# Retiming of the score-maximum pass in causal attention, and of the waits around the output mix in the slot layer

A Trainium2 kernel in raw Bass, reviewed for correctness before it was run.

## The reference

~~~python
import numpy as np
import jax
import jax.numpy as jnp
def _softmax(x, axis=-1):
    return jax.nn.softmax(x, axis=axis)
def _gelu(x):
    return jax.nn.gelu(x, approximate=True)
def _silu(x):
    return jax.nn.silu(x)
def _sigmoid(x):
    return jax.nn.sigmoid(x)
def _layernorm(x, axis=-1, eps=1e-05):
    m = jnp.mean(x, axis=axis, keepdims=True)
    v = jnp.var(x, axis=axis, keepdims=True)
    return (x - m) / jnp.sqrt(v + eps)
def _scatter_add(tgt, idx, src, axis=0):
    return tgt.at[idx].add(src)
def _segment_sum(src, seg, n):
    return jax.ops.segment_sum(src, seg, n)
kernel_name = 'mk_seq_preln_d2_jaxref_r8_9247a7'
def setup_inputs(seed: int=0):
    np.random.seed(seed)
    _w = jnp.asarray
    def _L0_attn_setup():
        import jax, jax.numpy as jnp
        import numpy as np
        import math
        EMBED_DIM = 128
        NUM_HEADS = 16
        HEAD_DIM = EMBED_DIM // NUM_HEADS
        def alibi_slopes(num_heads: int) -> np.ndarray:
            def slopes_pow2(n):
                start = 2.0 ** (-2.0 ** (-(math.log2(n) - 3)))
                return [start * start ** i for i in range(n)]
            if math.log2(num_heads).is_integer():
                return np.array(slopes_pow2(num_heads), dtype=np.float32)
            closest = 2 ** math.floor(math.log2(num_heads))
            extra = slopes_pow2(2 * closest)[closest:]
            return np.array(slopes_pow2(closest) + extra[:num_heads - closest], dtype=np.float32)
        key = jax.random.key(seed)
        ks = jax.random.split(key, 9)
        B, S, E = (2, 256, EMBED_DIM)
        scale = 1.0 / math.sqrt(E)
        x = jax.random.normal(ks[0], (B, S, E), dtype=jnp.float32)
        Wq = jax.random.normal(ks[1], (E, E), dtype=jnp.float32) * scale
        Wk = jax.random.normal(ks[2], (E, E), dtype=jnp.float32) * scale
        Wv = jax.random.normal(ks[3], (E, E), dtype=jnp.float32) * scale
        Wo = jax.random.normal(ks[4], (E, E), dtype=jnp.float32) * scale
        bq = jax.random.normal(ks[5], (E,), dtype=jnp.float32) * 0.01
        bk = jax.random.normal(ks[6], (E,), dtype=jnp.float32) * 0.01
        bv = jax.random.normal(ks[7], (E,), dtype=jnp.float32) * 0.01
        bo = jax.random.normal(ks[8], (E,), dtype=jnp.float32) * 0.01
        return {'x': x, 'Wq': Wq, 'bq': bq, 'Wk': Wk, 'bk': bk, 'Wv': Wv, 'bv': bv, 'Wo': Wo, 'bo': bo}
    _L0_attn_in = _L0_attn_setup()
    def _L0_ffn_setup():
        import jax, jax.numpy as jnp
        import numpy as np
        EMBED = 128
        D_FF = 4 * EMBED
        N_EXPERTS = 8
        TOP_K = 2
        B, S = (2, 128)
        key = jax.random.key(seed)
        ks = jax.random.split(key, 10)
        sc_d = 1.0 / np.sqrt(EMBED)
        sc_h = 1.0 / np.sqrt(D_FF)
        return {'inputs': jax.random.normal(ks[0], (B, S, EMBED), jnp.float32), 'rw1': jax.random.normal(ks[1], (EMBED, D_FF), jnp.float32) * sc_d, 'rb1': jnp.zeros((D_FF,), jnp.float32), 'rw2': jax.random.normal(ks[2], (D_FF, N_EXPERTS), jnp.float32) * sc_h, 'rb2': jnp.zeros((N_EXPERTS,), jnp.float32), 'W1': jax.random.normal(ks[3], (N_EXPERTS, EMBED, D_FF), jnp.float32) * sc_d, 'b1': jnp.zeros((N_EXPERTS, D_FF), jnp.float32), 'W2': jax.random.normal(ks[4], (N_EXPERTS, D_FF, EMBED), jnp.float32) * sc_h, 'b2': jnp.zeros((N_EXPERTS, EMBED), jnp.float32)}
    _L0_ffn_in = _L0_ffn_setup()
    def _L1_attn_setup():
        import jax, jax.numpy as jnp
        import numpy as np
        B, N, DIM, H, DH = (2, 256, 128, 16, 64)
        INNER = H * DH
        EPS = 1e-12
        MAX_LOG_SCALE = np.log(1.0 / 0.01)
        key = jax.random.key(seed)
        k1, k2, k3, k4 = jax.random.split(key, 4)
        x = jax.random.normal(k1, (B, N, DIM), dtype=jnp.float32)
        w_qkv = jax.random.normal(k2, (DIM, 3 * INNER), dtype=jnp.float32) * DIM ** (-0.5)
        w_out = jax.random.normal(k3, (INNER, DIM), dtype=jnp.float32) * INNER ** (-0.5)
        b_out = jax.random.normal(k4, (DIM,), dtype=jnp.float32) * 0.01
        logit_scale = jnp.full((H, 1, 1), jnp.log(10.0), dtype=jnp.float32)
        return {'x': x, 'w_qkv': w_qkv, 'w_out': w_out, 'b_out': b_out, 'logit_scale': logit_scale}
    _L1_attn_in = _L1_attn_setup()
    def _L1_ffn_setup():
        import jax, jax.numpy as jnp
        import numpy as np
        T, Z, D_DIM = (8, 256, 128)
        N_EXP, P_SLOT, H = (64, 32, 128)
        LN_EPS = 1e-05
        key = jax.random.key(seed)
        k = jax.random.split(key, 5)
        s = 0.02
        return {'x': jax.random.normal(k[0], (T, Z, D_DIM), dtype=jnp.float32), 'phi_w': jax.random.normal(k[1], (N_EXP * P_SLOT, D_DIM), dtype=jnp.float32) * s, 'phi_b': jax.random.normal(k[2], (N_EXP * P_SLOT,), dtype=jnp.float32) * s, 'expert_w': jax.random.normal(k[3], (N_EXP, D_DIM, H), dtype=jnp.float32) * s, 'expert_b': jax.random.normal(k[4], (N_EXP, H), dtype=jnp.float32) * s}
    _L1_ffn_in = _L1_ffn_setup()
    _d = {'L0_attn_x': _L0_attn_in['x'], 'L0_attn_Wq': _L0_attn_in['Wq'], 'L0_attn_bq': _L0_attn_in['bq'], 'L0_attn_Wk': _L0_attn_in['Wk'], 'L0_attn_bk': _L0_attn_in['bk'], 'L0_attn_Wv': _L0_attn_in['Wv'], 'L0_attn_bv': _L0_attn_in['bv'], 'L0_attn_Wo': _L0_attn_in['Wo'], 'L0_attn_bo': _L0_attn_in['bo'], 'L0_ffn_rw1': _L0_ffn_in['rw1'], 'L0_ffn_rb1': _L0_ffn_in['rb1'], 'L0_ffn_rw2': _L0_ffn_in['rw2'], 'L0_ffn_rb2': _L0_ffn_in['rb2'], 'L0_ffn_W1': _L0_ffn_in['W1'], 'L0_ffn_b1': _L0_ffn_in['b1'], 'L0_ffn_W2': _L0_ffn_in['W2'], 'L0_ffn_b2': _L0_ffn_in['b2'], 'L1_attn_w_qkv': _L1_attn_in['w_qkv'], 'L1_attn_w_out': _L1_attn_in['w_out'], 'L1_attn_b_out': _L1_attn_in['b_out'], 'L1_attn_logit_scale': _L1_attn_in['logit_scale'], 'L1_ffn_phi_w': _L1_ffn_in['phi_w'], 'L1_ffn_phi_b': _L1_ffn_in['phi_b'], 'L1_ffn_expert_w': _L1_ffn_in['expert_w'], 'L1_ffn_expert_b': _L1_ffn_in['expert_b']}
    _x0 = _d['L0_attn_x']
    _d['L0_attn_x'] = jax.random.normal(jax.random.fold_in(jax.random.key(seed), 1), (16, 512, 128), dtype=_x0.dtype)
    del _x0
    return _d
def reference(L0_attn_x, L0_attn_Wq, L0_attn_bq, L0_attn_Wk, L0_attn_bk, L0_attn_Wv, L0_attn_bv, L0_attn_Wo, L0_attn_bo, L0_ffn_rw1, L0_ffn_rb1, L0_ffn_rw2, L0_ffn_rb2, L0_ffn_W1, L0_ffn_b1, L0_ffn_W2, L0_ffn_b2, L1_attn_w_qkv, L1_attn_w_out, L1_attn_b_out, L1_attn_logit_scale, L1_ffn_phi_w, L1_ffn_phi_b, L1_ffn_expert_w, L1_ffn_expert_b):
    def _L0_attn_ref(x, Wq, bq, Wk, bk, Wv, bv, Wo, bo):
        import jax, jax.numpy as jnp
        import numpy as np
        import math
        EMBED_DIM = 128
        NUM_HEADS = 16
        HEAD_DIM = EMBED_DIM // NUM_HEADS
        def alibi_slopes(num_heads: int) -> np.ndarray:
            def slopes_pow2(n):
                start = 2.0 ** (-2.0 ** (-(math.log2(n) - 3)))
                return [start * start ** i for i in range(n)]
            if math.log2(num_heads).is_integer():
                return np.array(slopes_pow2(num_heads), dtype=np.float32)
            closest = 2 ** math.floor(math.log2(num_heads))
            extra = slopes_pow2(2 * closest)[closest:]
            return np.array(slopes_pow2(closest) + extra[:num_heads - closest], dtype=np.float32)
        B, S, E = x.shape
        H, D = (NUM_HEADS, HEAD_DIM)
        q = (x @ Wq.T + bq).reshape(B, S, H, D).transpose(0, 2, 1, 3)
        k = (x @ Wk.T + bk).reshape(B, S, H, D).transpose(0, 2, 1, 3)
        v = (x @ Wv.T + bv).reshape(B, S, H, D).transpose(0, 2, 1, 3)
        slopes = jnp.asarray(alibi_slopes(H))
        pos = jnp.arange(S, dtype=jnp.float32)
        rel = jnp.abs(pos[None, :] - pos[:, None])
        bias = -slopes[:, None, None] * rel[None, :, :]
        scores = jnp.einsum('bhqd,bhkd->bhqk', q, k) / math.sqrt(D)
        scores = scores + bias[None]
        causal = jnp.tril(jnp.ones((S, S), dtype=bool))
        scores = jnp.where(causal[None, None], scores, -jnp.inf)
        probs = jax.nn.softmax(scores, axis=-1)
        out = jnp.einsum('bhqk,bhkd->bhqd', probs, v)
        out = out.transpose(0, 2, 1, 3).reshape(B, S, E)
        return out @ Wo.T + bo
    def _L0_ffn_ref(inputs, rw1, rb1, rw2, rb2, W1, b1, W2, b2):
        import jax, jax.numpy as jnp
        import numpy as np
        EMBED = 128
        D_FF = 4 * EMBED
        N_EXPERTS = 8
        TOP_K = 2
        B, S = (2, 128)
        Bb, Ss, D = inputs.shape
        T = Bb * Ss
        xf = inputs.reshape(T, D)
        score = jax.nn.relu(xf @ rw1 + rb1) @ rw2 + rb2
        _, topi = jax.lax.top_k(score, TOP_K)
        mask = jnp.zeros(score.shape, bool).at[jnp.arange(T)[:, None], topi].set(True)
        gate = jax.nn.softmax(jnp.where(mask, score, -jnp.inf), axis=-1)
        out = jnp.zeros_like(xf)
        for e in range(N_EXPERTS):
            h = jax.nn.relu(xf @ W1[e] + b1[e])
            y = h @ W2[e] + b2[e]
            out = out + gate[:, e:e + 1] * y
        return out.reshape(Bb, Ss, D)
    def _L1_attn_ref(x, w_qkv, w_out, b_out, logit_scale):
        import jax, jax.numpy as jnp
        import numpy as np
        B, N, DIM, H, DH = (2, 256, 128, 16, 64)
        INNER = H * DH
        EPS = 1e-12
        MAX_LOG_SCALE = np.log(1.0 / 0.01)
        b, n, dim = x.shape
        h = logit_scale.shape[0]
        qkv = x @ w_qkv
        q, k, v = jnp.split(qkv, 3, axis=-1)
        split_heads = lambda t: t.reshape(b, n, h, -1).transpose(0, 2, 1, 3)
        q, k, v = (split_heads(q), split_heads(k), split_heads(v))
        qn = q / jnp.maximum(jnp.linalg.norm(q, axis=-1, keepdims=True), EPS)
        kn = k / jnp.maximum(jnp.linalg.norm(k, axis=-1, keepdims=True), EPS)
        scale = jnp.exp(jnp.minimum(logit_scale, MAX_LOG_SCALE))
        cos_dots = jnp.einsum('bhid,bhjd->bhij', qn, kn) * scale
        attn = jax.nn.softmax(cos_dots, axis=-1)
        out = jnp.einsum('bhij,bhjd->bhid', attn, v)
        out = out.transpose(0, 2, 1, 3).reshape(b, n, -1)
        return out @ w_out + b_out
    def _L1_ffn_ref(x, phi_w, phi_b, expert_w, expert_b):
        import jax, jax.numpy as jnp
        import numpy as np
        T, Z, D_DIM = (8, 256, 128)
        N_EXP, P_SLOT, H = (64, 32, 128)
        LN_EPS = 1e-05
        t, z, d = x.shape
        n = expert_w.shape[0]
        p = phi_w.shape[0] // n
        logits = (jnp.einsum('tzd,ed->tze', x, phi_w) + phi_b).reshape(t, z, n, p)
        D = jax.nn.softmax(logits, axis=3)
        C = jax.nn.softmax(logits, axis=2)
        X_tilde = jnp.einsum('tznp,tzd->npd', D, x)
        X_tilde = jnp.clip(X_tilde, -33000.0, 65000.0)
        mu = jnp.mean(X_tilde, axis=-1, keepdims=True)
        var = jnp.mean(jnp.square(X_tilde - mu), axis=-1, keepdims=True)
        X_tilde = (X_tilde - mu) * jax.lax.rsqrt(var + LN_EPS)
        X_tilde = jnp.tanh(X_tilde)
        Y_tilde = jnp.einsum('npd,ndH->npH', X_tilde, expert_w) + expert_b[:, None, :]
        Y = jnp.einsum('tznp,npH->tzH', C, Y_tilde)
        return Y
    x = L0_attn_x
    x = x + _L0_attn_ref(_layernorm(x, axis=-1), L0_attn_Wq, L0_attn_bq, L0_attn_Wk, L0_attn_bk, L0_attn_Wv, L0_attn_bv, L0_attn_Wo, L0_attn_bo)
    x = x + _L0_ffn_ref(_layernorm(x, axis=-1), L0_ffn_rw1, L0_ffn_rb1, L0_ffn_rw2, L0_ffn_rb2, L0_ffn_W1, L0_ffn_b1, L0_ffn_W2, L0_ffn_b2)
    x = x + _L1_attn_ref(_layernorm(x, axis=-1), L1_attn_w_qkv, L1_attn_w_out, L1_attn_b_out, L1_attn_logit_scale)
    x = x + _L1_ffn_ref(_layernorm(x, axis=-1), L1_ffn_phi_w, L1_ffn_phi_b, L1_ffn_expert_w, L1_ffn_expert_b)
    return x
_drawn_inputs = setup_inputs
def setup_inputs(seed=0):
    import zlib
    import numpy as np
    out = dict(_drawn_inputs(seed))
    spreads = {'L0_ffn_rb1': (0.0, 0.1),
     'L0_ffn_rb2': (0.0, 0.1),
     'L0_ffn_b1': (0.0, 0.1),
     'L0_ffn_b2': (0.0, 0.1),
     'L1_attn_logit_scale': (2.3025851249694824, 0.2)}
    factors = {'L0_attn_bq': 4.44,
     'L0_attn_bk': 64.0,
     'L1_attn_b_out': 3.485,
     'L1_ffn_phi_w': 3.264,
     'L1_ffn_phi_b': 30.311}
    for name, (base, spread) in spreads.items():
        noise = np.random.default_rng([zlib.crc32(name.encode()), seed]).standard_normal(out[name].shape)
        drawn = base * np.exp(spread * noise) if base else spread * noise
        out[name] = jnp.asarray(drawn.astype(out[name].dtype))
    for name, factor in factors.items():
        out[name] = (out[name] * factor).astype(out[name].dtype)
    return out
~~~

## The kernel before

This version passed the check below.

Parts that the change does not touch are left out, as marked.

~~~python
import math
from contextlib import ExitStack
import concourse.bass as bass
from concourse import mybir
ALU = mybir.AluOpType
ACT = mybir.ActivationFunctionType
AX = mybir.AxisListType
F32 = mybir.dt.float32
BF16 = mybir.dt.bfloat16
F16 = mybir.dt.float16
F32R = mybir.dt.float32r
P = 128
D = 128
BATCHES = 16
SEQ = 512
TILES = SEQ // P
HEADS = 16
LN_EPS = 1e-5
HD = D // HEADS
PARTS_Q = (0, 0, 0, 1, 1, 2)
PARTS_K = (0, 1, 2, 0, 1, 0)
ROW_ALIBI = len(PARTS_Q) * HD
ROW_MAX = ROW_ALIBI + 3
ROWS = ROW_MAX + 2
ST_AT = {0: 0, 1: 512, 3: 896, 2: 1024}
ST_COLS = 1280
VW = HD + 1
GROUP = 4
GROUPS = HEADS // GROUP
GW = P // GROUP
REPLICAS = len(PARTS_Q) + len(PARTS_K)
WEIGHT_LOADS = 11 + 1 + 4
MAX_HEADS = range(3, 12)
MAX_UNITS = [(qt, h, max(1, 4 // (qt + 1))) for qt in range(TILES) for h in range(0, HEADS, max(1, 4 // (qt + 1)))]
def order_of_work(after, front, back, first):
    units = iter(range(len(MAX_UNITS)))
    spread = sum(len(steps_of_head(h)) for h in MAX_HEADS)
    steps, taken = 0, 0
    work = []
    for h in range(HEADS):
        between = []
        if h == 0 and back:
            between.append(("values", 0))
        if h == 1 and back and not first:
            between.append(("turn_out", 0))
        if h == 2 and back and not first:
            between.append(("project", 0))
        if h == 12 and front:
            between.append(("turn_shifts", 0))
        if h == 13 and after:
            between.append(("turn_rows", 0))
        if h == 14 and after:
            between.append(("queries_keys", 0))
        for n, step in enumerate(steps_of_head(h)):
            if back:
                work.append(step)
            if n == 0:
                work += between
            if front and h in MAX_HEADS:
                steps += 1
                upto = steps * len(MAX_UNITS) // spread
                work += [("max", next(units)) for _ in range(upto - taken)]
                taken = upto
        if back and h % GROUP == 2 and h > GROUP:
            work.append(("turn", h // GROUP - 1))
        if h == MAX_HEADS[-1]:
            work += [("shifts", 0)] * front + [("rows", 0)] * after
    if back:
        work += [("attend", (GROUPS - 1, kt)) for kt in range(TILES)] + [("turn", GROUPS - 1)]
    return work
def steps_of_head(h):
    attends = [("attend", (h // GROUP - 1, kt)) for kt in range(TILES)] if h % GROUP == 0 and h else []
    return [("scores", h), *attends[:2], ("second_scores", h), *attends[2:], ("last_scores", h)]
def above_zero(eng, sem, value):
    if not isinstance(value, int) or value > 0:
        eng.wait_ge(sem, value)
class Memory:
    def __init__(self, nc, ctx):
        self.nc, self.ctx, self.sems = nc, ctx, []
        ctx.callback(self.give_back_semaphores)
    def sb(self, name, shape, dt=F32):
        return self.ctx.enter_context(self.nc.sbuf_tensor(name, shape, dt))
    def ps(self, name, shape, dt=F32):
        return self.ctx.enter_context(self.nc.psum_tensor(name, shape, dt))
    def sem(self, name):
        self.sems.append(self.nc.alloc_semaphore(name))
        return self.sems[-1]
    def give_back_semaphores(self):
        if self.sems:
            self.nc.clear_and_free_semaphores(self.sems)
            self.nc.all_engine_barrier()
class LayerNorm:
    def __init__(self, mem, tag, tiles=TILES):
        self.tiles = tiles
        self.stats = mem.sb(f"{tag}_stats", [P, tiles, 6])
        self.mv = mem.sb(f"{tag}_mv", [P, tiles, 2])
        self.rstd = mem.sb(f"{tag}_rstd", [P, tiles])
        self.stats_ready = mem.sem(f"{tag}_stats_ready")
        self.mv_ready = mem.sem(f"{tag}_mv_ready")
        self.var = mem.sb(f"{tag}_var", [P, tiles])
        self.power = mem.sb(f"{tag}_power", [P, tiles])
        self.eps = mem.sb(f"{tag}_eps", [P, tiles])
        self.carrier = mem.sb(f"{tag}_carrier", [P, 1])
        self.power_ready = mem.sem(f"{tag}_power_ready")
        self.var_ready = mem.sem(f"{tag}_var_ready")
        self.rstd_ready = mem.sem(f"{tag}_rstd_ready")
        self.ready = mem.sem(f"{tag}_ready")
    def set_up(self, nc, pool):
        nc.gpsimd.memset(self.power[:, :], -0.5).then_inc(self.power_ready, 1)
        nc.gpsimd.memset(self.eps[:, :], LN_EPS).then_inc(self.power_ready, 1)
        pool.wait_ge(self.power_ready, 2)
    def take_rstd(self, nc, pool, b):
        pool.wait_ge(self.mv_ready, b + 1)
        nc.gpsimd.tensor_tensor(self.var[:, :], self.mv[:, :, 1], self.eps[:, :], ALU.add).then_inc(self.var_ready, 1)
        pool.wait_ge(self.var_ready, b + 1)
        nc.gpsimd.tensor_tensor(self.rstd[:, :], self.var[:, :], self.power[:, :], ALU.pow).then_inc(self.rstd_ready, 1)
    def run(self, nc, dve, rows, out, b):
        self.take_statistics(nc, dve, rows, b)
        self.normalise(nc, dve, rows, out, b)
    def take_statistics(self, nc, dve, rows, b):
        for t in range(self.tiles):
            last = nc.vector.bn_stats(self.stats[:, t, :], rows(t))
        last.then_inc(self.stats_ready, 1)
        dve.wait_ge(self.stats_ready, b + 1)
        nc.vector.tensor_copy(self.carrier[:, :], self.stats[:, 0, 0:1])
        for t in range(self.tiles):
            last = nc.vector.bn_aggr(self.mv[:, t, :], self.stats[:, t, :])
        last.then_inc(self.mv_ready, 1)
    def normalise(self, nc, dve, rows, out, b):
        dve.wait_ge(self.rstd_ready, b + 1)
        for t in range(self.tiles):
            last = nc.vector.tensor_scalar(out[:, t, :], rows(t), self.mv[:, t, 0:1], self.rstd[:, t:t + 1],
                                           ALU.subtract, ALU.mult)
        last.then_inc(self.ready, 1)
def stage_causal_attention(nc, X, ident, x_in, w, c):
    with ExitStack() as ctx:
        mem = Memory(nc, ctx)
        sb, ps, sem = mem.sb, mem.ps, mem.sem
        wq, wk, wo = (sb(n, [D, D]) for n in ("a_wq", "a_wk", "a_wo"))
        wv = sb("a_wv", [D, HEADS * VW])
        bq, bk = sb("a_bq", [P, 1]), sb("a_bk", [P, 1])
        bv = sb("a_bv", [P, HEADS * VW])
        bo = sb("a_bo", [1, D])
        ones = sb("a_ones", [1, P])
        identb = sb("a_identb", [P, P], BF16)
        mask_qk = sb("a_mask_qk", [P, P], BF16)
        mask_kq = sb("a_mask_kq", [P, P], BF16)
        xn = sb("a_xn", [P, TILES, D])
        xnT = [sb(f"a_xnT{i}", [D, SEQ]) for i in range(2)]
        full = [sb(f"a_full_{n}", [P, SEQ]) for n in "qk"]
        rest = [sb(f"a_rest_{n}", [P, SEQ]) for n in "qk"]
        parts = [sb(f"a_parts_{n}", [P, 3, SEQ], BF16) for n in "qk"]
        heads_q = [sb(f"a_heads_q{i}", [ROWS, HEADS, SEQ], BF16) for i in range(2)]
        heads_k = [sb(f"a_heads_k{i}", [ROWS, HEADS, SEQ], BF16) for i in range(2)]
        parts_dram = nc.dram_tensor("a_parts_dram", [2, P, 3, SEQ], BF16).ap()
        v = sb("a_v", [P, TILES, HEADS * GW])
        neg_max = sb("a_neg_max", [P, TILES, HEADS])
        max_parts = sb("a_max_parts", [P, TILES, 2, HEADS], BF16)
        maxT = sb("a_maxT", [2 * HEADS, SEQ], BF16)
        probs = [sb(f"a_probs{i}", [P, GROUP, ST_COLS]) for i in range(2)]
        group_out = [sb(f"a_group_out{i}", [P, SEQ]) for i in range(2)]
        rsum = sb("a_rsum", [P, TILES, GROUP])
        heads_out = sb("a_heads_out", [P, TILES, D])
        outT = sb("a_outT", [D, SEQ])
        ps_st = ps("a_ps_st", [P, 3 * 512])
        ps_max = ps("a_ps_max", [P, 2, 512])
        ps_out = ps("a_ps_out", [P, 2, 512])
        ps_misc = ps("a_ps_misc", [P, 512])
        ln = LayerNorm(mem, "a_ln")
        x0_loaded, x_loaded, w_loaded = sem("a_x0_loaded"), sem("a_x_loaded"), sem("a_w_loaded")
        ones_ready = sem("a_ones_ready")
        xnT_made, xnT_ready = sem("a_xnT_made"), sem("a_xnT_ready")
        q_made, k_made = sem("a_q_made"), sem("a_k_made")
        made = [q_made, k_made]
        full_ready = [sem(f"a_full_{n}_ready") for n in "qk"]
        hi_ready = [sem(f"a_hi_{n}_ready") for n in "qk"]
        rest_ready = [sem(f"a_rest_{n}_ready") for n in "qk"]
        mid_ready = [sem(f"a_mid_{n}_ready") for n in "qk"]
        lo_ready = [sem(f"a_lo_{n}_ready") for n in "qk"]
        parts_stored = sem("a_parts_stored")
        heads_loaded = [sem(f"a_heads_loaded{i}") for i in range(2)]
        max_made, max_taken = sem("a_max_made"), sem("a_max_taken")
        max_hi_ready, max_parts_ready = sem("a_max_hi_ready"), sem("a_max_parts_ready")
        maxT_made, maxT_ready = sem("a_maxT_made"), sem("a_maxT_ready")
        max_rows_loaded = [sem(f"a_max_rows_loaded{i}") for i in range(2)]
        v_made, v_ready = sem("a_v_made"), sem("a_v_ready")
        st_a_made, st_b_made = sem("a_st_a_made"), sem("a_st_b_made")
        exp_a_done, exp_b_done = sem("a_exp_a_done"), sem("a_exp_b_done")
        av_done = sem("a_av_done")
        v_zeroed = sem("a_v_zeroed")
        group_out_ready, group_turned = sem("a_group_out_ready"), sem("a_group_turned")
        rsum_ready, heads_out_ready = sem("a_rsum_ready"), sem("a_heads_out_ready")
        outT_made, outT_ready = sem("a_outT_made"), sem("a_outT_ready")
        proj_made, x_added = sem("a_proj_made"), sem("a_x_added")
        loads = [(wq, w["wqT"]), (wk, w["wkT"]), (wo, w["woT"]), (wv, w["wvT"]), (bq, w["bq"]), (bk, w["bk"]),
                 (bo, w["bo"]), (identb, c["ident_bf16"]), (mask_qk, c["mask_qk"]), (mask_kq, c["mask_kq"]),
                 (ident, c["ident"])]
        x_view = x_in.rearrange("b (t p) d -> p (b t) d", p=P)
        with nc.Block() as block:
            def pipeline(eng, step):
                step(0, None, None, 1, 0, None, None)
                step(1, 0, None, 0, 0, 0, None)
                step(2, 1, 0, 1, 1, 0, 0)
                with eng.Fori(0, (BATCHES - 4) // 2) as i:
                    step(2 * i + 3, 2 * i + 2, 2 * i + 1, 0, i + 1, i + 1, i)
                    step(2 * i + 4, 2 * i + 3, 2 * i + 2, 1, i + 2, i + 1, i + 1)
                step(BATCHES - 1, BATCHES - 2, BATCHES - 3, 0, BATCHES // 2 - 1, BATCHES // 2 - 1, BATCHES // 2 - 2)
                step(None, BATCHES - 1, BATCHES - 2, 1, None, BATCHES // 2 - 1, BATCHES // 2 - 1)
                step(None, None, BATCHES - 1, 0, None, None, BATCHES // 2 - 1)
            def work_of(after, front, back):
                return order_of_work(after is not None, front is not None, back is not None,
                                     isinstance(back, int) and back == 0)
            @block.sync
            def _(sp):
                sp.dma_start(X[:, 0:TILES, :], x_view[:, 0:TILES, :]).then_inc(x0_loaded, 16)
                for dst, src in loads:
                    sp.dma_start(dst[:, :], src).then_inc(w_loaded, 16)
                sp.dma_start(bv[:, :], w["bv"].partition_broadcast(P)).then_inc(w_loaded, 16)
                for i in range(2):
                    sp.dma_start(heads_k[i][ROW_ALIBI:ROWS, :, :], c["rows_k"]).then_inc(w_loaded, 16)
                    sp.dma_start(heads_q[i][ROW_ALIBI:ROW_MAX, :, :], c["rows_q"]).then_inc(w_loaded, 16)
                sp.dma_start(X[:, TILES:, :], x_view[:, TILES:, :]).then_inc(x_loaded, 16)
                def step(after, b, bb, par, ka, kb, kbb):
                    if b is not None:
                        sp.wait_ge(maxT_ready, b + 1)
                        for part in range(2):
                            sp.dma_start(heads_q[par][ROW_MAX + part:ROW_MAX + part + 1, :, :],
                                         maxT[part * HEADS:(part + 1) * HEADS, :])\
# ... lines 229 to 527 left out
EXPERTS = 8
FF = 512
FF_TILES = FF // P
UNITS = 1 + EXPERTS
HIDDEN_RING = 3
ACT_TILES = 3
TOP_K = 2
def stage_experts(nc, X, ident, w, c):
    with ExitStack() as ctx:
# ... lines 537 to 581 left out
        ADDS = EXPERTS + 1
# ... lines 583 to 586 left out
        BIAS_AFTER, ROWS_AFTER = 2, 4
# ... lines 588 to 801 left out
CHEADS = 16
CHD = 64
CINNER = CHEADS * CHD
PAIR_TILES = CINNER // P
NORM_FLOOR = 1e-12
MAX_SCALE = 100.0
LOG_MAX_SCALE = math.log(MAX_SCALE)
EXP_ROOM = 75.0
BANK_HEADS = 512 // CHD
BANK_PAIRS = 512 // P
RAWS = 4
QK_TILES = 2 * PAIR_TILES
QK_BANKS = 2 * CINNER // 512
V_BANKS = TILES * CINNER // 512
VC = CHD + 1
STEPS = CHEADS
LEAD = 2
UNIT = 256.0
STATISTICS_STEP = 7
NORMALISE_STEP = 9
TURN_STEP = STEPS - LEAD - 1
def stage_cosine_attention(nc, X, ident, w, c):
    with ExitStack() as ctx:
# ... lines 825 to 871 left out
        ROWS_OF = (slice(0, CHD), slice(CHD, P))
# ... lines 873 to 1197 left out
SEXPERTS = 64
SLOTS = 32
ALL_SLOTS = SEXPERTS * SLOTS
SLOT_TILES = ALL_SLOTS // P
TILE_EXPERTS = P // SLOTS
ROW_TILES = BATCHES * TILES
HALF = ALL_SLOTS // 2
BANK = 512
BANKS = ALL_SLOTS // BANK
BANK_TILES = BANK // P
SLOT_LOW, SLOT_HIGH = -33000.0, 65000.0
def stage_slots(nc, X, ident, w, c, out):
    with ExitStack() as whole:
# ... lines 1211 to 1254 left out
        with ExitStack() as ctx:
# ... lines 1256 to 1274 left out
            LN_GROUPS = 4
            GROUP_BATCHES = BATCHES // LN_GROUPS
# ... lines 1277 to 1292 left out
            with nc.Block() as block:
# ... lines 1294 to 1340 left out
                def _(dve):
# ... lines 1342 to 1389 left out
                    dve.wait_ge(experts_loaded, 16 * (TILE_EXPERTS + 1))
                    for bank in range(BANKS):
                        tiles = slice(bank * BANK_TILES, (bank + 1) * BANK_TILES)
                        dve.wait_ge(experts_made, bank + 1)
                        last = nc.vector.tensor_tensor(slot_out[:, tiles, :], ps_slots[:, tiles, :], expert_b[:, tiles, :], ALU.add)
                    last.then_inc(slot_out_ready, 1)
                @block.scalar
                def _(act):
# ... lines 1398 to 1400 left out
                    for b in range(BATCHES):
                        act.wait_ge(xnT_made, b + 1)
                        nc.scalar.activation(xnT[:, SEQ * b:SEQ * (b + 1)], ps_logits[:, b % BANKS * BANK:(b % BANKS + 1) * BANK],
                                             ACT.Copy).then_inc(xnT_ready, 1)
                        if b == GROUP_BATCHES - 1:
# ... lines 1406 to 1413 left out
                        above_zero(act, logits_made, 2 * (n - 2))
                        nc.scalar.activation(rowsT[buf][0][:, :], xnT[:, bass.ds(P * n, P)], ACT.Copy).then_inc(rowsT_high_ready, 1)
                    def step(n, buf):
                        for half in range(2):
                            cols = slice(half * HALF, (half + 1) * HALF)
                            act.wait_ge(shifted, 2 * n + half + 1)
                            nc.scalar.activation(expd3[buf][:, cols], expd3[buf][:, cols], ACT.Exp).then_inc(exp_done, 1)
                            if half == 0 and there(n + 2 if isinstance(n, int) else n):
                                fetch(n + 2, (buf + 2) % 3)
                    fetch(0, 0)
                    fetch(1, 1)
                    tiles_in_threes(act, step, 0)
                    act.wait_ge(slot_normed, 1)
                    nc.scalar.activation(slots[:, :, :], slots[:, :, :], ACT.Tanh).then_inc(slot_tanh, 1)
                    act.wait_ge(slotsT_made, 1)
                    nc.scalar.activation(slotsT[:, :], ps_logits[:, :], ACT.Copy).then_inc(slotsT_ready, 1)
                @block.tensor
                def _(pe):
                    mm = nc.tensor.matmul
                    for b in range(BATCHES):
                        pe.wait_ge(ln.ready, b // GROUP_BATCHES + 1)
                        above_zero(pe, xnT_ready, b - BANKS + 1)
                        for t in range(TILES):
                            at = b % BANKS * BANK + t * P
                            last = nc.tensor.transpose(ps_logits[:, at:at + P], xn_all[:, TILES * b + t, :], ident[:, :])
                        last.then_inc(xnT_made, 1)
                    pe.wait_ge(xnT_ready, BATCHES)
                    pe.wait_ge(bias_loaded, 48)
                    pe.wait_ge(phiT_ready, 1)
                    pe.wait_ge(ones_ready, 3)
                    pe.wait_ge(zeros_ready, 1)
                    def all_slots_plus_nothing(start, stop):
                        for bank in range(BANKS):
                            last = mm(ps_slots[:, bank * BANK_TILES:(bank + 1) * BANK_TILES, :].rearrange("p s d -> p (s d)"),
                                      zeros[:, 0:P], zeros[:, :], start=start, stop=stop)
                        return last
                    all_slots_plus_nothing(True, False)
                    def step(n, buf):
                        m = n - 2
                        for half in range(2):
                            if there(n):
                                pe.wait_ge(rowsT_ready, n + 1)
                                above_zero(pe, shifted, 2 * n + half - 1)
                                logits(mm, ps_logits, rowsT[buf], 2 * half)
                                logits(mm, ps_logits, rowsT[buf], 2 * half + 1).then_inc(logits_made, 1)
                            if there(m if isinstance(n, int) else n):
                                pe.wait_ge(weights_ready, 2 * m + half + 1)
                                for s in range(half * SLOT_TILES // 2, (half + 1) * SLOT_TILES // 2):
                                    last = mm(ps_slots[:, s, :], expd3[(buf + 1) % 3][:, s * P:(s + 1) * P],
                                              xn_all[:, bass.ds(m, 1), :].rearrange("p o d -> p (o d)"), start=False, stop=False)
                                if half == 1:
                                    last.then_inc(mixed, 1)
                    tiles_in_threes(pe, step, 2)
                    all_slots_plus_nothing(False, True).then_inc(slots_made, 1)
                    pe.wait_ge(slot_tanh, 1)
                    for s in range(SLOT_TILES):
                        last = nc.tensor.transpose(ps_logits[:, s * P:(s + 1) * P], slots[:, s, :], ident[:, :])
                    last.then_inc(slotsT_made, 1)
                    pe.wait_ge(slotsT_ready, 1)
                    pe.wait_ge(experts_loaded, 16 * (TILE_EXPERTS + 1))
                    for n in range(SEXPERTS):
                        s, j = n // TILE_EXPERTS, n % TILE_EXPERTS
                        last = mm(ps_slots[j * SLOTS:(j + 1) * SLOTS, s, :], slotsT[:, n * SLOTS:(n + 1) * SLOTS],
                                  expert_w[:, n, :], start=True, stop=True)
                        if n % (SEXPERTS // BANKS) == SEXPERTS // BANKS - 1:
                            last.then_inc(experts_made, 1)
        with ExitStack() as ctx:
            mem = Memory(nc, ctx)
            sb, ps, sem = mem.sb, mem.ps, mem.sem
            weights = [sb(f"d_weights{i}", [P, ALL_SLOTS]) for i in range(2)]
            weightsT = [sb(f"d_weightsT{i}", [P, SLOT_TILES, P]) for i in range(2)]
            ps_logits = ps("d_ps_logits2", [P, ALL_SLOTS])
            ps_turn = ps("d_ps_turn", [P, 2, BANK])
            ps_out = ps("d_ps_out", [P, BANK])
            rowsT_high_ready, rowsT_ready, logits_made, peak_ready, shifted, exp_done = (
                sem(f"d2_{n}") for n in ("rowsT_high_ready", "rowsT_ready", "logits_made", "peak_ready", "shifted", "exp_done"))
            total_ready, inverse_ready, weights_ready, turned, weightsT_ready, mixed, added = (
                sem(f"d2_{n}") for n in ("total_ready", "inverse_ready", "weights_ready", "turned", "weightsT_ready", "mixed", "added"))
            stored, half_peak_ready = sem("d2_stored"), sem("d2_half_peak_ready")
            out_view = out.rearrange("b (t p) d -> p (b t) d", p=P)
            with nc.Block() as block:
                @block.sync
                def _(sp):
                    def store(n):
                        sp.wait_ge(added, n + 1)
                        sp.dma_start(out_view[:, bass.ds(n, 1), :], X[:, bass.ds(n, 1), :]).then_inc(stored, 16)
                    store(0)
                    with sp.Fori(1, ROW_TILES) as n:
                        store(n)
                    sp.wait_ge(stored, 16 * ROW_TILES)
                @block.gpsimd
                def _(pool):
                    rest = (rowsT_high_ready, rowsT_ready)
                    rows_rest(pool, rest, 0, 0)
                    rows_rest(pool, rest, 1, 1)
                    def step(n, par):
                        if there(n + 2 if isinstance(n, int) else n):
                            rows_rest(pool, rest, n + 2, par)
                        if there(n):
                            pool.wait_ge(inverse_ready, n + 1)
                            pool.wait_ge(exp_done, n + 1)
                            above_zero(pool, turned, BANKS * (n - 1))
                            nc.gpsimd.tensor_tensor(
                                weights[par][:, :].rearrange("p (e s) -> p e s", s=SLOTS),
                                expd[par][:, :].rearrange("p (e s) -> p e s", s=SLOTS),
                                total[:, 0, :].unsqueeze(1).to_broadcast([P, SEXPERTS, SLOTS]), ALU.mult).then_inc(weights_ready, 1)
                    tiles_in_pairs(pool, step, 0)
                @block.vector
                def _(dve):
                    def half_peak(n, half):
                        dve.wait_ge(logits_made, 2 * n + half + 1)
                        nc.vector.tensor_reduce(peak[:, half, :], ps_logits[:, half * HALF:(half + 1) * HALF]
                                                .rearrange("p (e s) -> p s e", s=SLOTS), AX.X, ALU.max).then_inc(half_peak_ready, 1)
                    def shift(n, par):
                        dve.wait_ge(half_peak_ready, 2 * (n + 1))
                        nc.vector.tensor_tensor(peak[:, 0, :], peak[:, 0, :], peak[:, 1, :], ALU.max).then_inc(peak_ready, 1)
                        dve.wait_ge(peak_ready, n + 1)
                        above_zero(dve, weights_ready, n - 1)
                        nc.vector.tensor_tensor(expd[par][:, :].rearrange("p (e s) -> p e s", s=SLOTS),
                                                ps_logits[:, :].rearrange("p (e s) -> p e s", s=SLOTS),
                                                peak[:, 0, :].unsqueeze(1).to_broadcast([P, SEXPERTS, SLOTS]),
                                                ALU.subtract).then_inc(shifted, 1)
                    def invert(n, par):
                        dve.wait_ge(exp_done, n + 1)
                        above_zero(dve, weights_ready, n)
                        nc.vector.tensor_reduce(total[:, 0, :], expd[par][:, :].rearrange("p (e s) -> p s e", s=SLOTS),
                                                AX.X, ALU.add).then_inc(total_ready, 1)
                        dve.wait_ge(total_ready, n + 1)
                        nc.vector.reciprocal(total[:, 0, :], total[:, 0, :]).then_inc(inverse_ready, 1)
                    def add(n):
                        dve.wait_ge(mixed, n + 1)
                        x = X[:, bass.ds(n, 1), :].rearrange("p o d -> p (o d)")
                        nc.vector.tensor_tensor(x, ps_out[:, 0:D], x, ALU.add).then_inc(added, 1)
                    def step(n, par):
                        if there(n):
                            half_peak(n, 1)
                            shift(n, par)
                        if there(n - 2 if isinstance(n, int) else n):
                            add(n - 2)
                        if there(n + 1 if isinstance(n, int) else n):
                            half_peak(n + 1, 0)
                        if there(n):
                            invert(n, par)
                    half_peak(0, 0)
                    tiles_in_pairs(dve, step, 2)
                @block.scalar
                def _(act):
                    def fetch(n, par):
                        above_zero(act, logits_made, 2 * (n - 1))
                        nc.scalar.activation(rowsT[par][0][:, :], xnT[:, bass.ds(P * n, P)], ACT.Copy).then_inc(rowsT_high_ready, 1)
                    def step(n, par):
                        if there(n):
                            act.wait_ge(shifted, n + 1)
                            nc.scalar.activation(expd[par][:, :], expd[par][:, :], ACT.Exp).then_inc(exp_done, 1)
                        if there(n + 2 if isinstance(n, int) else n):
                            fetch(n + 2, par)
                        if there(n - 1 if isinstance(n, int) else n):
                            for bank in range(BANKS):
                                copy(n - 1, 1 - par, bank)
                    def copy(n, par, bank):
                        act.wait_ge(turned, BANKS * n + bank + 1)
                        above_zero(act, mixed, n - 1)
                        tiles = slice(bank * BANK_TILES, (bank + 1) * BANK_TILES)
                        nc.scalar.activation(weightsT[par][:, tiles, :],
                                             ps_turn[:, bank % 2, :].rearrange("p (s t) -> p s t", t=P), ACT.Copy)\
                            .then_inc(weightsT_ready, 1)
                    fetch(0, 0)
                    fetch(1, 1)
                    tiles_in_pairs(act, step, 1)
                @block.tensor
                def _(pe):
                    mm = nc.tensor.matmul
                    def turn(n, par, bank):
                        above_zero(pe, weightsT_ready, BANKS * n + bank - 1)
                        for j in range(BANK_TILES):
                            s = bank * BANK_TILES + j
                            last = nc.tensor.transpose(ps_turn[:, bank % 2, j * P:(j + 1) * P], weights[par][:, s * P:(s + 1) * P],
                                                       ident[:, :])
                        last.then_inc(turned, 1)
                    def step(n, par):
                        back = there(n - 2 if isinstance(n, int) else n)
                        m = n - 2
                        if there(n):
                            pe.wait_ge(rowsT_ready, n + 1)
                            above_zero(pe, shifted, n)
                        for half in range(2):
                            if there(n):
                                logits(mm, ps_logits, rowsT[par], 2 * half)
                                logits(mm, ps_logits, rowsT[par], 2 * half + 1).then_inc(logits_made, 1)
                            if back and half == 0:
                                pe.wait_ge(weights_ready, m + 1)
                            if back:
                                turn(m, par, 2 * half)
                                turn(m, par, 2 * half + 1)
                        if back:
                            pe.wait_ge(weightsT_ready, BANKS * (m + 1))
                            above_zero(pe, added, m)
                            for s in range(SLOT_TILES):
                                last = mm(ps_out[:, 0:D], weightsT[par][:, s, :], slot_out[:, s, :],
                                          start=(s == 0), stop=(s == SLOT_TILES - 1))
                            last.then_inc(mixed, 1)
                    tiles_in_pairs(pe, step, 2)
def build(nc, x_in, w, c, out):
    with ExitStack() as ctx:
        mem = Memory(nc, ctx)
        X = mem.sb("x_rows", [P, BATCHES * TILES, D])
        ident = mem.sb("ident", [P, P])
        stage_causal_attention(nc, X, ident, x_in, w, c)
        stage_experts(nc, X, ident, w, c)
        stage_cosine_attention(nc, X, ident, w, c)
        stage_slots(nc, X, ident, w, c, out)
def laid_out(a):
    import numpy as np
    bfloat16 = "bfloat16"
    w = {}
    w["wqT"], w["wkT"], w["woT"] = (np.ascontiguousarray(a[f"L0_attn_W{n}"].T) for n in "qko")
    wv = np.zeros((D, HEADS, VW), np.float32)
    wv[:, :, :HD] = a["L0_attn_Wv"].T.reshape(D, HEADS, HD)
    w["wvT"] = wv.reshape(D, HEADS * VW)
    bv = np.ones((HEADS, VW), np.float32)
    bv[:, :HD] = a["L0_attn_bv"].reshape(HEADS, HD)
    w["bv"] = bv.reshape(HEADS * VW)
    w["bq"], w["bk"] = (a[f"L0_attn_b{n}"].reshape(D, 1) for n in "qk")
    w["bo"] = a["L0_attn_bo"].reshape(1, D)
    c = {}
    c["ident"] = np.eye(P, dtype=np.float32)
    c["ident_bf16"] = np.eye(P).astype(bfloat16)
    after = np.triu(np.ones((P, P)), 1)
    c["mask_qk"] = (-1e30 * after).astype(bfloat16)
    c["mask_kq"] = (-1e30 * after.T).astype(bfloat16)
    slopes = np.array([2.0 ** (-(h + 1) / 2) for h in range(HEADS)], np.float32)
    decay = slopes[:, None] * np.arange(SEQ, dtype=np.float32)
    rows = []
    for _ in range(3):
        rows.append(decay.astype(bfloat16))
        decay = decay - rows[-1].astype(np.float32)
    one = np.ones((HEADS, SEQ), bfloat16)
    c["rows_k"] = np.stack([*rows, one, one])
    c["rows_q"] = np.stack([one, one, one])
    more_layouts(a, w, c)
    return w, c
def kernel(**inputs):
    import numpy as np
    import concourse.bacc as bacc
    from concourse.bass_utils import run_bass_kernel_spmd
    a = {n: np.asarray(x) for n, x in inputs.items()}
    w, c = laid_out(a)
    nc = bacc.Bacc("TRN2", target_bir_lowering=False, num_devices=1)
    arrays, aps = {}, {}
    for kind, named in (("x", {"x": a["L0_attn_x"]}), ("w", w), ("c", c)):
        for n, x in named.items():
            x = np.ascontiguousarray(x)
            arrays[f"in_{kind}_{n}"] = x
            aps[kind, n] = nc.dram_tensor(f"in_{kind}_{n}", x.shape, mybir.dt.from_np(x.dtype), kind="ExternalInput").ap()
    out = nc.dram_tensor("out_dram", a["L0_attn_x"].shape, F32, kind="ExternalOutput").ap()
    build(nc, aps["x", "x"], {n: aps["w", n] for n in w}, {n: aps["c", n] for n in c}, out)
    return run_bass_kernel_spmd(nc, [arrays], core_ids=[0]).results[0]["out_dram"]
def more_layouts(a, w, c):
    import numpy as np
    w["rw1"], w["W1"], w["W2"], w["b2"], w["rw2"] = (a[f"L0_ffn_{n}"] for n in ("rw1", "W1", "W2", "b2", "rw2"))
    w["rb2"] = a["L0_ffn_rb2"].reshape(1, EXPERTS)
    b1 = np.concatenate([a["L0_ffn_rb1"][None], a["L0_ffn_b1"]]).reshape(UNITS, FF_TILES, P)
    w["b1"] = np.ascontiguousarray(b1.transpose(2, 0, 1))
    c["earlier"] = np.tril(np.ones((EXPERTS, EXPERTS), np.float32), -1)
    w["qkv"] = a["L1_attn_w_qkv"]
    out = np.zeros((VC, CHEADS, D + 1), np.float32)
    out[:CHD, :, :D] = a["L1_attn_w_out"].reshape(CHEADS, CHD, D).transpose(1, 0, 2)
    out[CHD, :, D] = 1
    w["out"] = out
    w["b_out"] = a["L1_attn_b_out"]
    w["log_scale"] = a["L1_attn_logit_scale"].reshape(CHEADS)
    w["phiT"] = np.ascontiguousarray(a["L1_ffn_phi_w"].T)
    w["phi_b"] = a["L1_ffn_phi_b"].reshape(1, ALL_SLOTS)
    w["expert_w"], w["expert_b"] = a["L1_ffn_expert_w"], a["L1_ffn_expert_b"]
~~~

## The change

The change takes stalls off the tensor engine in two stages. In causal attention, the row-maximum units of the next batch are spread over heads 4 to 10 instead of 3 to 11. They then start when that batch's head rows have had longer to load, and the shifts and the next layer norm come out one head earlier. In the slot layer, the final mixing matmuls wait for the transposed weights bank by bank, so the first banks are multiplied while the scalar engine still copies the later ones.

~~~diff
--- before.py
+++ after.py
@@ -29,9 +29,9 @@
 GROUPS = HEADS // GROUP
 GW = P // GROUP
 REPLICAS = len(PARTS_Q) + len(PARTS_K)
 WEIGHT_LOADS = 11 + 1 + 4
-MAX_HEADS = range(3, 12)
+MAX_HEADS = range(4, 11)
 MAX_UNITS = [(qt, h, max(1, 4 // (qt + 1))) for qt in range(TILES) for h in range(0, HEADS, max(1, 4 // (qt + 1)))]
 def order_of_work(after, front, back, first):
     units = iter(range(len(MAX_UNITS)))
     spread = sum(len(steps_of_head(h)) for h in MAX_HEADS)
@@ -1605,11 +1605,12 @@
                             if back:
                                 turn(m, par, 2 * half)
                                 turn(m, par, 2 * half + 1)
                         if back:
-                            pe.wait_ge(weightsT_ready, BANKS * (m + 1))
                             above_zero(pe, added, m)
                             for s in range(SLOT_TILES):
+                                if s % BANK_TILES == 0:
+                                    pe.wait_ge(weightsT_ready, BANKS * m + s // BANK_TILES + 1)
                                 last = mm(ps_out[:, 0:D], weightsT[par][:, s, :], slot_out[:, s, :],
                                           start=(s == 0), stop=(s == SLOT_TILES - 1))
                             last.then_inc(mixed, 1)
                     tiles_in_pairs(pe, step, 2)
~~~

## The check

The check is the build for the chip, then a run in the instruction-level simulator with its race detector on. The run must end, and the outputs must be finite and agree with the reference within bounds. The ways it can end:

A. it passes
B. a data race: two accesses to the same memory (SBUF, PSUM or DRAM) that nothing orders, a PSUM bank conflict among them
C. a semaphore race: a wait that different increments can meet, or an increment or clear that is not ordered with a wait and can change what the wait sees
D. deadlock or hang: instructions wait on each other for ever, whether the build finds the cycle, the simulator stops, or the run times out
E. NaN or inf turns up in an output or on the way
F. wrong values: finite, but they differ from the reference by more than the check allows
G. a read of memory that was never written or still holds another tile's data, or an access out of bounds
H. the build refuses the kernel: no space, an operand or instruction that the hardware rules do not allow, or a check of the builder such as low-precision accumulation
I. the chip stops the program with an error

## The review, before the run

**Output mix, `weightsT` (ACT writes, PE reads).** ACT's `copy` adds one to `weightsT_ready` per bank, in bank order, four per row tile. After bank k of tile m the count is 4m+k+1. The new wait is `BANKS * m + s // BANK_TILES + 1`, taken at s = 0, 4, 8, 12, which gives 4m+1 to 4m+4. Matmul s reads `weightsT[par][:, s, :]`, and bank s//4 covers tiles 4k to 4k+3. Each read is therefore behind its own copy, and the last wait equals the old `BANKS * (m + 1)`. Only ACT increments this semaphore, in program order, so no wait can be met by a wrong increment.

**Reuse of `weightsT[par]`.** `copy(n, ...)` still waits for `mixed` at n-1, meaning tile n-2 in the same buffer is fully multiplied. `mixed` is still raised by the last matmul only, so this is closed.

**`ps_out`.** `above_zero(pe, added, m)` still precedes the `start=True` matmul. DVE has read tile m-1 before the bank is overwritten. No other PE instruction falls inside the group of 16, so waits between its matmuls do not disturb accumulation. DVE reads only after `mixed`.

**Deadlock in the mix.** Before the mix, `turn` for bank 3 has already waited for 4m+2, so the first two new waits are met on arrival. The other two need copies of banks 2 and 3. Those need `turned` at 4m+3 and 4m+4, already issued by PE, and `mixed` at m-1, from the previous mix. Nothing needs a later PE instruction.

**Edges.** At n = 2, m = 0 and the first wait is 1. In the tail n is an integer and `back` guards it. Inside the loop the expression has the same form as ACT's `BANKS * n + bank + 1`. It adds three register-valued waits per step, which is a small register cost.

**Maximum units, counts.** `steps_of_head` gives 7 steps for heads 4 and 8 and 3 for the others in range: 7+3+3+3+7+3+3 = 29. `MAX_UNITS` holds 4+8+16+16 = 44. `spread` is computed from the same range, so at the last step `upto` is 29·44//29 = 44. Every unit is emitted once, at most two per step, as before (44 over 35). The generator is not overrun.

**Order of the list.** `shifts` and `rows` now follow head 10, after `("turn", 1)`. All 44 units still precede `shifts`, and `turn_shifts` (12), `turn_rows` (13) and `queries_keys` (14) still follow. The order among the PE items that transpose or project, some of them likely users of `ps_misc`, is unchanged: values, turn_out, project, turn 0, turn 1, turn_shifts, turn_rows, queries_keys, turn 2, turn 3. DVE still meets turn 1 before `shifts`, so a `turn_shifts` that is ordered through `max_parts_ready` stays ordered.

**Buffers touched by the move.** `xn`, `max_parts`, `neg_max` and `maxT` are reused once per batch. The earlier readers of `max_parts` and `xn` sit at heads 12 and 13 of the previous trip, still before heads 4 to 10 of this one. Starting the maxima later gives the head-row loads more time. `rows` reads only input rows of the batch after, and the visible `take_rstd` and `normalise` count by batch, not by position.

**Trips without `back` or `front`.** Trip 0 emits only `rows` at head 10, then turn_rows and queries_keys. Trip 1 emits the 44 units without scores. Both keep producer before consumer.

**Least trust.** The engine bodies that consume the list are not shown. A wait there computed from a fixed position, or another use of `MAX_HEADS`, would be the way to fail. The list keeps every dependency pointing backwards, and the visible counts go by unit or batch, so this looks unlikely.

**Numerics and space.** No arithmetic, dtype, shape or allocation changes. The accumulation order over s is the same.

A 0.90, B 0.03, C 0.01, D 0.03, E 0.005, F 0.01, G 0.005, H 0.01, I 0.00

Forecast: A

## The result

The version passed the check.

## An earlier try

An earlier version of this change deadlocked:

~~~text
DeadlockException: Deadlock detected!
simulate(): machine quiescent with 56 timeline(s) still parked — deadlock:
  core 0 I-1469: parked on SemWait { wait: SyncWait { sync_type: semaphore, id: 131, ant_name: Some("a_maxT_made"), wait_mode: sem_ge_imm, wait_value: Some(1), wait_reg: None }, receive_overhead_ns: 8 }
  core 0 I-1471: parked on DeviceAcquire { device: Engine { engine: Activation, component: WAIT_STAGE }, role: OTHER, parts: DeviceParts { mask: 65535, mode: 0 } }
  core 0 I-1473: parked on DeviceAcquire { device: Engine { engine: Activation, component: WAIT_STAGE }, role: OTHER, parts: DeviceParts { mask: 65535, mode: 0 } }
  core 0 I-229: parked on SemWait { wait: SyncWait { sync_type: semaphore, id: 101, ant_name: Some("a_ln_mv_ready"), wait_mode: sem_ge_imm, wait_value: Some(2), wait_reg: None }, receive_overhead_ns: 35 }
  core 0 I-231: parked on DeviceAcquire { device: Engine { engine: Pool, component: WAIT_STAGE }, role: OTHER, parts: DeviceParts { mask: 65535, mode: 0 } }
  core 0 I-2325: parked on DeviceAcquire { device: Engine { engine: PE, component: WAIT_STAGE }, role: OTHER, parts: DeviceParts { mask: 65535, mode: 0 } }
[cut]
~~~

From that version to this one:

~~~diff
--- before.py
+++ after.py
@@ -24,19 +24,19 @@
 ROWS = ROW_MAX + 2
 ST_AT = {0: 0, 1: 512, 3: 896, 2: 1024}
 ST_COLS = 1280
 VW = HD + 1
 GROUP = 4
 GROUPS = HEADS // GROUP
 GW = P // GROUP
 REPLICAS = len(PARTS_Q) + len(PARTS_K)
 WEIGHT_LOADS = 11 + 1 + 4
-MAX_HEADS = range(4, 13)
+MAX_HEADS = range(4, 11)
 MAX_UNITS = [(qt, h, max(1, 4 // (qt + 1))) for qt in range(TILES) for h in range(0, HEADS, max(1, 4 // (qt + 1)))]
 def order_of_work(after, front, back, first):
     units = iter(range(len(MAX_UNITS)))
     spread = sum(len(steps_of_head(h)) for h in MAX_HEADS)
     steps, taken = 0, 0
     work = []
     for h in range(HEADS):
         between = []
         if h == 0 and back:
@@ -1600,21 +1600,22 @@
                             if there(n):
                                 logits(mm, ps_logits, rowsT[par], 2 * half)
                                 logits(mm, ps_logits, rowsT[par], 2 * half + 1).then_inc(logits_made, 1)
                             if back and half == 0:
                                 pe.wait_ge(weights_ready, m + 1)
                             if back:
                                 turn(m, par, 2 * half)
                                 turn(m, par, 2 * half + 1)
                         if back:
-                            pe.wait_ge(weightsT_ready, BANKS * (m + 1))
                             above_zero(pe, added, m)
                             for s in range(SLOT_TILES):
+                                if s % BANK_TILES == 0:
+                                    pe.wait_ge(weightsT_ready, BANKS * m + s // BANK_TILES + 1)
                                 last = mm(ps_out[:, 0:D], weightsT[par][:, s, :], slot_out[:, s, :],
                                           start=(s == 0), stop=(s == SLOT_TILES - 1))
                             last.then_inc(mixed, 1)
                     tiles_in_pairs(pe, step, 2)
 def build(nc, x_in, w, c, out):
     with ExitStack() as ctx:
         mem = Memory(nc, ctx)
         X = mem.sb("x_rows", [P, BATCHES * TILES, D])
         ident = mem.sb("ident", [P, P])
~~~

## Which parts matter

Each of these was run through the same check:

- the change without its part at lines 33 to 33 (from `MAX_HEADS = range(3, 12)`) of the kernel before: passed the check
- the change without its part at lines 1609 to 1612 (from `pe.wait_ge(weightsT_ready, BANKS * (m + 1))`) of the kernel before: passed the check

## Why

The version passed. Runs with either part left out passed too, so each part passes this check on its own and neither needs the other to pass it.

**Order of the attention list.** `order_of_work` builds one list. It ties `shifts` and `rows` to `if h == MAX_HEADS[-1]:`, but fixes the consumer at `if h == 12 and front:`, which places `turn_shifts` right after the first step of head 12. The list therefore works only while the range ends at head 11 or earlier.

With `range(4, 11)` the last maximum head is 10. `spread` is 7+3+3+3+7+3+3 = 29, and `upto` ends at 29·44//29 = 44. All 44 units and then `shifts` stand before head 12.

**The earlier try.** It used `range(4, 13)` with the old wait in the slot layer. The run without the change at lines 1609 to 1612 is `range(4, 11)` with that same old wait, and it passed. The two differ only in the range, so the range caused the deadlock.

The count shows how. Heads 4 to 12 give 39 steps, of which 32 lie before head 12. At that point 32·44//39 = 36 units are listed. Head 12 then lists, in this order, `turn_shifts`, the remaining 8 units, `shifts` and `rows`.

Going by the names, `turn_shifts` on the tensor engine transposes what `shifts` on the vector engine writes. On the tensor engine the waiting `turn_shifts` comes first and the 8 units come after it. On the vector engine those 8 maxima come before `shifts`. The tensor engine waits for `shifts`, and the vector engine waits for units queued behind that wait.

The log fits. ACT is parked on `a_maxT_made` at 1, the first batch's transpose. Pool is parked on `a_ln_mv_ready` at 2. In `take_rstd` that is b = 1, the `after` batch of `step(1, 0, None, 0, 0, 0, None)`, the first trip with a `front`. Its `rows` entry stands after `shifts`, so on this account it was not reached.

**`weightsT`, bank by bank.** ACT raises `weightsT_ready` once per bank in order, so bank k of tile m brings the count to 4m+k+1. The new `pe.wait_ge(weightsT_ready, BANKS * m + s // BANK_TILES + 1)` asks for exactly that before the first matmul that reads the bank.

Leaving off `+ 1` would ask for 4m+k. Banks 0 and 1 would still be ordered, because `turn` for bank 3 has already waited for 4m+2. Banks 2 and 3 could be read before their copies. This is not run.

**Progress of the copies.** ACT copies tile m in its step m+1, after `fetch(m + 3)`. That fetch waits for `logits_made` at 2(m+2) = 2m+4, which the tensor engine reached in its step m+1. The mix of tile m is in step m+2, so ACT needs nothing from beyond it. The copy's own `above_zero(act, mixed, n - 1)` needs only the mix of tile m-2.

**Reuse and accumulation.** `mixed` is still raised only by the last of the 16 matmuls, which protects the same `weightsT` buffer two tiles later. `above_zero(pe, added, m)` still precedes the `start=(s == 0)` matmul, so `ps_out` has been read before it is overwritten.

**Not settled.** The engine bodies that consume the attention list are left out, so the link from `shifts` to `turn_shifts` rests on names, counts and the log. The tensor engine's own semaphore wait is in the cut part of the log. No timing is shown, so whether either part saves time is open.

## On a chip

No chip run and no timing is shown, so any gain from the later start or the finer waits is open. The bank-by-bank order should carry over, because each `weightsT_ready` increment is attached to the ACT copy itself, and the Trainium skill's PSUM page says such increments fire when the instruction completes.

## The review in hindsight

The forecast was right. The deciding step for attention was "All 44 units still precede `shifts`, and `turn_shifts` (12), `turn_rows` (13) and `queries_keys` (14) still follow", backed by the counts 29 and 44. That is the property the earlier try broke. The review also went through trip 1, the trip in which that try hung. For the mix, the deciding step was 4m+k+1 against the four new waits.

One limit left unstated and two small slips remain, and none of them changes the forecast. Under least trust it pointed at "A wait there computed from a fixed position, or another use of `MAX_HEADS`" in bodies that are not shown. The fixed position that mattered in the earlier try is in the visible code: `if h == 12 and front:` against `if h == MAX_HEADS[-1]:`. The review checked it for this range but did not state the limit, a last head of at most 11.

In the mix it says the copies need "`mixed` at m-1, from the previous mix". The count m-1 is reached by the mix of tile m-2, as its own paragraph on buffer reuse has it. It also closed the deadlock question without following `fetch` on ACT, whose wait for 2m+4 is met one tensor-engine step earlier.

## What to carry to other kernels

When a change moves the range over which work is spread, look for other entries of the same schedule that sit at fixed positions, and count how many units are listed before each. Here a range ending at head 12 left 8 of 44 units and their consumer's input behind the consumer, and the run deadlocked; a range ending at head 10 passed. When one wait is split into several, check that each asks for the count reached by the very piece read next, and that the semaphore guarding buffer reuse is still raised by the last reader.
